# A change to a kernel

A Trainium2 kernel in Tile for eight cores. Each change is traced through the code before it is run; then its result is given, and at the end why.

## The inputs

From the reference program:

~~~python
kernel_name = 'mk_decoder_postln_d1_seqx_r4_b71158'
~~~

The reference program's inputs, by name, type and shape, before any split over the cores:

~~~text
x: bfloat16 [16, 256, 512]
ctx_2048: bfloat16 [16, 256, 512]
L0_attn_W_Q: bfloat16 [16, 512, 128]
L0_attn_W_K: bfloat16 [16, 512, 128]
L0_attn_W_V: bfloat16 [16, 512, 128]
L0_attn_W_O: bfloat16 [16, 128, 512]
L0_attn_b_Q: bfloat16 [16, 128]
L0_attn_b_K: bfloat16 [16, 128]
L0_attn_b_V: bfloat16 [16, 128]
L0_attn_b_O: bfloat16 [512]
L0_xattn_Wh: bfloat16 [4, 128, 128]
L0_xattn_wg_w: bfloat16 [512, 512]
L0_xattn_wo_w: bfloat16 [512, 512]
L0_xattn_gn_gamma: bfloat16 [512]
L0_xattn_gn_beta: bfloat16 [512]
L0_ffn_w1: bfloat16 [1408, 512]
L0_ffn_w2: bfloat16 [1408, 512]
L0_ffn_w3: bfloat16 [512, 1408]
~~~

## The kernel

This version passes the check below.

~~~python
import ml_dtypes
import numpy as np
import concourse.bass as bass
import concourse.tile as tile
from concourse import mybir
from concourse.libnrt import PhysicalAddress, get_dma_mask_from_physical, logical_to_physical_core_id
BF = mybir.dt.bfloat16
F32 = mybir.dt.float32
AF = mybir.ActivationFunctionType
OP = mybir.AluOpType
AX = mybir.AxisListType
ALL = [list(range(8))]
RANKS = ("core_a", "core_b", "hbm")
NH = 16
LAG = 3
RS = float(1.0 / np.sqrt(128.0))
def input_shard_spec():
    return {
        "x": (RANKS, None, None),
        "ctx_2048": (RANKS, None, None),
        "L0_ffn_w1": (RANKS, None),
        "L0_ffn_w2": (RANKS, None),
        "L0_ffn_w3": (RANKS, None),
    }
def _routes(arm):
    first = arm.logical - arm.logical % 8
    me = int(arm) % 128
    order = []
    for r in range(8):
        ph = logical_to_physical_core_id(first + r, arm.node_id_4, trn_type="TRN2")
        order.append((bin(get_dma_mask_from_physical(me, ph)).count("1"), r, ph))
    taken, res = 0, {}
    for _, r, ph in sorted(order):
        free = get_dma_mask_from_physical(me, ph) & ~taken
        eng = [e for e in range(16) if free >> e & 1][:2]
        m = sum(1 << e for e in eng)
        taken |= m
        pa = PhysicalAddress.from_phys(ph)
        res[r] = (pa.rid, pa.pnc, m)
    return arm.logical % 8, res
NARM = 256
def _die_routes(arm):
    first, r = arm.logical - arm.logical % 8, arm.logical % 8
    me = int(arm) % 128
    def pick(q, n, taken):
        ph = logical_to_physical_core_id(first + q, arm.node_id_4, trn_type="TRN2")
        free = get_dma_mask_from_physical(me, ph) & ~taken
        m = sum(1 << e for e in [e for e in range(16) if free >> e & 1][:n])
        pa = PhysicalAddress.from_phys(ph)
        return pa.rid, pa.pnc, m
    hop_a, taken = [pick(r ^ 4, 8, 0)], 0
    taken = hop_a[0][2]
    for q in range(4):
        hop_a.append(pick(r - r % 4 + q, 2, taken))
        taken |= hop_a[-1][2]
    hop_b, taken = [], 0
    for q in range(4):
        if q != r % 4:
            hop_b.append(pick(r - r % 4 + q, 4, taken))
            taken |= hop_b[-1][2]
    return r, hop_a, hop_b
I32 = mybir.dt.int32
NEWTON_S = 2.0 ** (-4.0 / 9.0)
NEWTON_K = float(0x5F3759DF) - (4.0 / 9.0) * 2 ** 23
def _route0(arm):
    ph = logical_to_physical_core_id(arm.logical - arm.logical % 8, arm.node_id_4, trn_type="TRN2")
    m = get_dma_mask_from_physical(int(arm) % 128, ph)
    m = sum(1 << e for e in [e for e in range(16) if m >> e & 1][:8])
    pa = PhysicalAddress.from_phys(ph)
    return pa.rid, pa.pnc, m
def _send(tc, cc, items):
    for arm in tc.SwitchCoreId([mybir.EngineType.Pool], n=NARM):
        me, res = _routes(arm)
        for k, src, dst in items:
            cc.remote_dma_fused([
                bass.RemoteDMATransfer(dma_engine_mask=m, pieces=[
                    ([a], [bass.Dst(d, rid=rid, pnc=pnc, write_sem=cc.sems[k].sem)])
                    for a, d in zip(src(r), dst(me), strict=True)])
                for r, (rid, pnc, m) in res.items()])
def _decay():
    gam = (1.0 - 2.0 ** (-5.0 - np.arange(4, dtype=np.float32))).astype(np.float32)
    idx = np.arange(256, dtype=np.float32)
    expo = idx[None, :] - idx[:, None]
    with np.errstate(over="ignore"):
        d = np.where(expo[None] <= 0, gam[:, None, None] ** expo[None], 0.0).astype(np.float32)
    return d / np.sqrt(d.sum(axis=-1, dtype=np.float32))[:, None, :]
def _decay_tables():
    d = _decay() * np.float32(RS)
    dt = d.transpose(0, 2, 1)
    e1 = dt[:, 0:128, 0:128].transpose(1, 0, 2).reshape(128, 8, 64).transpose(1, 0, 2)
    e2 = np.stack([dt[:, 0:128, 128:256], dt[:, 128:256, 128:256]], 0)
    e2 = e2.reshape(8, 128, 128)
    return np.ascontiguousarray(np.concatenate([e1, e2], axis=2), dtype=np.float32)
def _signs():
    pm = np.zeros((128, 114), dtype=ml_dtypes.bfloat16)
    for c0, n in ((0, 64), (64, 48)):
        pm[0:n, c0:c0 + n] = np.eye(n)
        pm[n:2 * n, c0:c0 + n] = -np.eye(n)
        pm[0:2 * n, 112 + (n == 48)] = np.repeat([1.0, -1.0], n)
    return pm
def kernel(tc: tile.TileContext, ins: dict, outs: list) -> None:
    nc = tc.nc
    out = outs[0]
    x, ctx = ins["x"], ins["ctx_2048"]
    WQ, WK, WV, WO = (ins["L0_attn_W_" + c] for c in "QKVO")
    vec, act, pe, pool, sp = nc.vector, nc.scalar, nc.tensor, nc.gpsimd, nc.sync
    q_i, k_i = np.arange(128)[:, None], np.arange(128)[None, :]
    tri = np.where(k_i <= q_i, 0.0, 1e5).astype(np.float32)
    mask_t = nc.inline_tensor(np.concatenate([tri, np.zeros((128, 128), np.float32), tri], 1), name="mask_t")
    id_t = nc.inline_tensor(np.eye(128, dtype=ml_dtypes.bfloat16), name="id_t")
    pm_t = nc.inline_tensor(_signs(), name="pm_t")
    dec_t = nc.inline_tensor(_decay_tables(), name="dec_t")
    with (
        tc.sbuf_pool(name="per", bufs=1) as per,
        tc.sbuf_pool(name="st", bufs=4) as stp,
        tc.psum_pool(name="ps", bufs=1) as ps,
        tc.manual_schedule(engines={mybir.EngineType.PE, mybir.EngineType.SP}),
    ):
        def T(shape, dt, name):
            return per.tile(shape, dt, name=name)
        early_cm = tc.sbuf_pool(name="early", bufs=1)
        early = early_cm.__enter__()
        def E(shape, dt, name):
            return early.tile(shape, dt, name=name)
        def mm_ps(shape=(128, 512), dt=F32):
            return ps.tile(list(shape), dt, name="mm", tag="mm", bufs=2)
        def ch_ps(shape=(128, 512), dt=F32):
            return ps.tile(list(shape), dt, name="ch", tag="ch", bufs=2)
        def sc_ps(shape=(128, 512), dt=F32):
            return ps.tile(list(shape), dt, name="sc", tag="sc", bufs=2)
        def tr_ps(shape):
            return ps.tile(list(shape), BF, name="tr", tag="tr", bufs=1)
        f4n = [0]
        def f4():
            f4n[0] += 1
            return per.tile([128, 2112], BF, name="f4", bufs=3)
        warm = E([128, 512], BF, "warm")
        vec.memset(warm[:], 0.0)
        wp = sc_ps()
        for _ in range(10):
            pe.matmul(wp[:], warm[:, 0:128], warm[:], start=True, stop=True)
        pid = nc.partition_id()
        wq, wkk, wv, bvb = {}, {}, {}, {}
        def ldw(src, h0, n, tag, bufs):
            return early.tile([128, n, 4, 128], BF, name=tag, bufs=bufs), src, h0
        def go(a, lo, hi, eng=sp):
            t, src, h0 = a
            eng.dma_start(out=t[:, lo:hi], in_=src[h0 + lo:h0 + hi].rearrange("h (p k) e -> p h (k e)", k=4))
        xb = T([128, 4, 512], BF, "xb")
        def load_x(s, eng=sp):
            for b in range(2):
                eng.dma_start(out=xb[:, 2 * b + s, :], in_=x[b, s * 128:(s + 1) * 128, :])
        def load_v(ph, g):
            a = ldw(WV, 4 * g, 4, "wv", 2)
            wv[ph, g] = a[0]
            go(a, 0, 4)
            if ph == 0:
                sp.dma_start(out=bvb[:, g * 512:(g + 1) * 512],
                             in_=ins["L0_attn_b_V"][4 * g:4 * g + 4, :].rearrange("h e -> (h e)").unsqueeze(0).to_broadcast([128, 512]))
        bvb = T([128, 2048], BF, "bvb")
        ident = T([128, 128], BF, "ident")
        msk = T([128, 384], F32, "msk")
        def load_heads(ph, h, first=False):
            a, c = ldw(WQ, h, 2, "wq", 3), ldw(WK, h, 2, "wkk", 3)
            wq[ph, h // 2], wkk[ph, h // 2] = a[0], c[0]
            if first:
                go(a, 0, 1, act)
                go(c, 0, 1)
                go(a, 1, 2, act)
                go(c, 1, 2)
            else:
                go(a, 0, 2)
                go(c, 0, 2)
        sp.dma_start(out=xb[:, 0, :], in_=x[0, 0:128, :])
        act.dma_start(out=xb[:, 2, :], in_=x[1, 0:128, :])
        sp.dma_start(out=ident[:], in_=id_t[:, :])
        load_heads(0, 0, True)
        vecs = E([40, 128], BF, "vecs")
        for n, c in enumerate("QK"):
            pool.dma_start(out=vecs[n * 16:(n + 1) * 16, :], in_=ins["L0_attn_b_" + c][:, :])
        pool.dma_start(out=vecs[32:36, :], in_=ins["L0_xattn_gn_gamma"][:].rearrange("(h e) -> h e", h=4))
        pool.dma_start(out=vecs[36:40, :], in_=ins["L0_xattn_gn_beta"][:].rearrange("(h e) -> h e", h=4))
        sp.dma_start(out=msk[:], in_=mask_t[:, :])
        load_v(0, 0)
        load_heads(0, 2)
        load_heads(0, 4)
        load_v(0, 1)
        wo = T([128, NH, 512], BF, "wo")
        w1s, w3t = f4(), f4()
        w1a = w1s[:, 0:1024].rearrange("p (n d) -> p n d", n=2)
        w1b = w1s[0:96, 1024:2048].rearrange("p (n d) -> p n d", n=2)
        w3s = w3t[:, 0:1408]
        pm = E([128, 114], BF, "pm")
        mine8 = E([128, 3, 704], BF, "mine8")
        mine = [mine8[:, n, :] for n in range(3)]
        def load_ffn():
            for n, nm in enumerate(("L0_ffn_w1", "L0_ffn_w2")):
                sp.dma_start(out=w1a[:, n, :], in_=ins[nm][0:128, :])
                for k in range(2):
                    sp.dma_start(out=w1b[48 * k:48 * k + 48, n, :], in_=ins[nm][128:176, :])
            for k in range(2):
                sp.dma_start(out=w3s[64 * k:64 * k + 64, :], in_=ins["L0_ffn_w3"][:, :])
            sp.dma_start(out=pm[:], in_=pm_t[:, :])
        cb = {}
        whx = E([128, 4, 128], BF, "whx")
        bo = T([128, 512], BF, "bo")
        wg = T([128, 4, 512], BF, "wg")
        wox = T([128, 4, 512], BF, "wox")
        dec = T([128, 192], F32, "dec")
        def load_ctx(k):
            if k == 0:
                sp.dma_start(out=whx[:], in_=ins["L0_xattn_Wh"].rearrange("h d e -> d h e"))
            cb[k] = early.tile([128, 512], BF, name="cb", bufs=2)
            b, t = divmod(k, 2)
            sp.dma_start(out=cb[k][:], in_=ctx[b, t * 128:(t + 1) * 128, :])
        def load_wo(k):
            h = k * 4
            sp.dma_start(out=wo[:, h:h + 4, :], in_=WO[h:h + 4].rearrange("h e d -> e h d"))
        def load_rest():
            sp.dma_start(out=bo[:], in_=ins["L0_attn_b_O"][:].unsqueeze(0).to_broadcast([128, 512]))
            sp.dma_start(out=dec[:], in_=dec_t[bass.ds(pid, 1)].rearrange("o p f -> (o p) f"))
        def load_gate():
            sp.dma_start(out=wg[:], in_=ins["L0_xattn_wg_w"].rearrange("(h p) d -> p h d", p=128))
            sp.dma_start(out=wox[:], in_=ins["L0_xattn_wo_w"].rearrange("(h p) d -> p h d", p=128))
        nident = E([128, 128], BF, "nident")
        vec.tensor_scalar(nident[:], ident[:], -1.0, None, OP.mult)
        ones = T([128, 128], BF, "ones")
        vec.memset(ones[:], 1.0)
        onesf = T([128, 128], F32, "onesf")
        vec.memset(onesf[:], 1.0)
        xT = early.tile([128, 4, 2, 2, 128], BF, name="xT")
        def x_trans(s, bs=(0, 1)):
            for b in bs:
                tp = ch_ps((128, 4, 128), BF)
                for dk in range(4):
                    pe.transpose(tp[:, dk, :], xb[:, 2 * b + s, dk::4], ident[:])
                if s == 0 and b == 1:
                    act.copy(xT[:, :, s, b, :], tp[:])
                else:
                    vec.tensor_copy(xT[:, :, s, b, :], tp[:])
        x_trans(0)
        tp = tr_ps((128, 40))
        pe.transpose(tp[:], vecs[:], ident[0:40, 0:40])
        vT = T([128, 40], F32, "vT")
        vec.tensor_copy(vT[:], tp[:])
        nbq = T([128, 16], F32, "nbq")
        vec.tensor_scalar(nbq[:], vT[:, 0:16], -RS, None, OP.mult)
        qT, kT, vS, zT = {}, {}, {}, {}
        def qk_proj(s, h):
            qT[s, h] = per.tile([128, 2, 128], BF, name="qT", bufs=3)
            kT[s, h] = per.tile([128, 2, 128], BF, name="kT%d" % s, bufs=3 if s else NH)
            p = mm_ps((128, 2, 256))
            for n, w in enumerate((wq, wkk)):
                for dk in range(4):
                    pe.matmul(p[:, n, :], w[s, h // 2][:, h % 2, dk, :], xT[:, dk, s, :, :], start=dk == 0, stop=dk == 3)
            for n, (t, bias, scale) in enumerate(((qT[s, h], nbq[:, h:h + 1], -RS), (kT[s, h], vT[:, 16 + h:17 + h], 1.0))):
                d = t[:].rearrange("p b q -> p (b q)")
                if h % 2 == 0:
                    act.activation(d, p[:, n, :], AF.Identity, bias=bias, scale=scale)
                else:
                    vec.tensor_scalar(d, p[:, n, :], scale, bias, OP.mult, OP.add)
        def v_proj(s, g, b):
            if b == 0:
                vS[s, g] = per.tile([128, 2, 512], BF, name="vS%d" % s, bufs=2 if s else 4)
            p = mm_ps()
            for dk in range(4):
                pe.matmul(p[:], xT[:, dk, s, b, :], wv[s, g][:, :, dk, :], start=dk == 0, stop=dk == 3)
            vec.tensor_tensor(vS[s, g][:, b, :], p[:], bvb[:, g * 512:(g + 1) * 512], OP.add)
        live = {}
        def attn_scores(s, h):
            w = 128 * (s + 1)
            lo = 128 * s
            sc = sc_ps((128, 2, 256))
            sm = stp.tile([128, 2], F32, name="sm")
            nm = stp.tile([128, 2], F32, name="nm")
            rs = stp.tile([128, 2], F32, name="rs")
            ms = per.tile([128, 2, 256], F32, name="ms", bufs=2)
            e = per.tile([128, 2, 256], BF, name="e", bufs=4)
            for b in range(2):
                for c in range(s + 1):
                    pe.matmul(sc[:, b, c * 128:(c + 1) * 128], qT[s, h][:, b, :], kT[c, h][:, b, :], start=True, stop=True)
            for b in range(2):
                vec.tensor_tensor_reduce(ms[:, b, 0:w], sc[:, b, 0:w], msk[:, lo:lo + w], 1.0, 3.0e38,
                                         OP.add, OP.min, nm[:, b:b + 1])
                act.activation(e[:, b, 0:w], ms[:, b, 0:w], AF.Exp, bias=nm[:, b:b + 1], scale=-1.0,
                               accum_out=sm[:, b:b + 1])
            vec.reciprocal(rs[:], sm[:])
            for b in range(2):
                (pool if s == 0 and h < 8 else vec).tensor_scalar(e[:, b, 0:w], e[:, b, 0:w], rs[:, b:b + 1], None, OP.mult)
            live[s, h] = e
        last = [None]
        def attn_t(s, h):
            e = live.pop((s, h))
            n = s + 1
            tp = tr_ps((128, 2, 2, 128))
            for b in range(2):
                for c in range(n):
                    pe.transpose(tp[:, c, b, :], e[:, b, c * 128:(c + 1) * 128], ident[:])
            eT = per.tile([128, 2, 2, 128], BF, name="eT", bufs=2)
            last[0] = vec.tensor_copy(eT[:, 0:n], tp[:, 0:n]).ins
            live[s, h] = eT
        def attn_z(s, h):
            eT = live.pop((s, h))
            n = s + 1
            z = ps.tile([128, 2, 128], F32, name="z", tag="z", bufs=1)
            hs = slice((h % 4) * 128, (h % 4 + 1) * 128)
            for b in range(2):
                for c in range(n):
                    pe.matmul(z[:, b, :], vS[c, h // 4][:, b, hs], eT[:, c, b, :], start=c == 0, stop=c == s)
            if h == 0:
                zT[s] = per.tile([128, NH, 2, 128], BF, name="zT", bufs=1)
            act.copy(zT[s][:, h], z[:])
        gs = E([128, 8], F32, "gs")
        w1f, w2f = T([128, 4, 1408], BF, "w1f"), T([128, 4, 1408], BF, "w2f")
        w3q = T([128, 8, 11, 64], BF, "w3q")
        gall = E([128, 8, 8], F32, "gall")
        def gamma_abs(i):
            if i == 0:
                pool.memset(gs[:], 0.0)
            if i == 0 or i == 1:
                todo = ((128, w1a[:, i, :], i),)
            elif i == 2 or i == 3:
                todo = ((48, w1b[0:48, i - 2, :], 3 + i - 2),)
            else:
                k = i - 4
                todo = ((64, w3s[0:64, 512 * k:min(1408, 512 * k + 512)], (2, 5, 6)[k]),)
            for np_, w, col in todo:
                t = early.tile([128, 512], BF, name="qa", bufs=2)
                act.activation(t[0:np_, 0:w.shape[-1]], w, AF.Abs, accum_out=gs[0:np_, col:col + 1])
        def gamma_exchange():
            with tc.collective(replica_groups=ALL, shared_outs=[gall[:]], sems=1) as cc:
                inc = cc.remote_dma_broadcast_einops(gall[:], gs[:], remote_sem=cc.sems[0], repeat="R p f -> S p R f")
                cc.wait_inc(cc.sems[0], inc, acquire=[gall[:]])
        thr, nthr = E([128, 3], F32, "thr"), E([128, 3], F32, "nthr")
        qneg = {}
        qneg = {}
        sgn = E([128, 2], F32, "sgn")
        def qt_ps(dst, w, t):
            pe.matmul(dst, w, ident[:], start=True, stop=False)
            pe.matmul(dst, t, nident[:], start=False, stop=True)
        def quantize(k):
            if k == 0:
                p = tr_ps((128, 128)).bitcast(F32) if False else mm_ps((128, 64))
                pe.matmul(p[:], onesf[:], gall[:].rearrange("p r c -> p (r c)"), start=True, stop=True)
                tot = E([128, 8], F32, "tot")
                vec.tensor_reduce(tot[:], p[:].rearrange("p (r c) -> p c r", r=8), AX.X, OP.add)
                vec.tensor_tensor(thr[:, 2:3], tot[:, 2:3], tot[:, 5:6], OP.add)
                vec.tensor_tensor(thr[:, 2:3], thr[:, 2:3], tot[:, 6:7], OP.add)
                vec.tensor_tensor(thr[:, 0:2], tot[:, 0:2], tot[:, 3:5], OP.add)
                vec.tensor_scalar(thr[:], thr[:], 0.5 / (1408.0 * 512.0), 0.5e-8, OP.mult, OP.add)
                vec.tensor_scalar(nthr[:], thr[:], -1.0, None, OP.mult)
                vec.tensor_copy(sgn[:], pm[:, 112:114])
            elif k <= 2:
                n = k - 1
                t = early.tile([128, 512], BF, name="qn%d" % n, bufs=1)
                pool.tensor_scalar(t[:], w1a[:, n, :], nthr[:, n:n + 1], None, OP.is_lt)
                pool.tensor_scalar(w1a[:, n, :], w1a[:, n, :], thr[:, n:n + 1], None, OP.is_gt)
                pool.tensor_scalar(w1b[:, n, :], w1b[:, n, :], sgn[0:96, 1:2], thr[0:96, n:n + 1], OP.mult, OP.is_gt)
                qneg[n] = t
            elif k == 3:
                pool.tensor_scalar(w3s, w3s, sgn[:, 0:1], thr[:, 2:3], OP.mult, OP.is_gt)
            elif k <= 7:
                n, d0 = (k - 4) // 2, 2 * (k % 2)
                m3 = mine[n].rearrange("p (k c) -> p k c", k=4)
                tp = ch_ps((128, 2, 176))
                for dk in range(2):
                    ds = slice((d0 + dk) * 128, (d0 + dk + 1) * 128)
                    qt_ps(tp[:, dk, 0:128], w1a[:, n, ds], qneg[n][:, ds])
                    pe.matmul(tp[:, dk, 128:176], w1b[:, n, ds], pm[0:96, 64:112], start=True, stop=True)
                act.copy(m3[:, d0:d0 + 2, :], tp[:])
            elif k <= 9:
                lo, hi = (0, 6) if k == 8 else (6, 11)
                tp = ch_ps((128, 6, 64))
                for j in range(lo, hi):
                    pe.matmul(tp[:, j - lo, :], w3s[:, j * 128:(j + 1) * 128], pm[:, 0:64], start=True, stop=True)
                act.copy(mine[2].rearrange("p (j c) -> p j c", j=11)[:, lo:hi, :], tp[:, 0:hi - lo, :])
        qc = {}
        def quant_pieces(n, m):
            w = (w1f, w2f, w3q)[n]
            if n == 2:
                return [w[:, m].rearrange("p j c -> p (j c)")]
            return [w[:, dk, m * 176:(m + 1) * 176] for dk in range(4)]
        def quant_mine(n):
            return [mine[n]] if n == 2 else [mine[n][:, dk * 176:(dk + 1) * 176] for dk in range(4)]
        def quant_hop(h):
            if h == 0:
                qc["cm"] = tc.collective(replica_groups=ALL, shared_outs=[w1f[:], w2f[:], w3q[:]], sems=6)
                qc["cc"] = qc["cm"].__enter__()
            cc = qc["cc"]
            for arm in tc.SwitchCoreId([mybir.EngineType.Pool], n=NARM):
                me, hop_a, hop_b = _die_routes(arm)
                for n in range(3):
                    src = quant_mine(n) if h == 0 else quant_pieces(n, me ^ 4)
                    dst = quant_pieces(n, me if h == 0 else me ^ 4)
                    cc.remote_dma_fused([
                        bass.RemoteDMATransfer(dma_engine_mask=m, pieces=[
                            ([a], [bass.Dst(d, rid=rid, pnc=pnc, write_sem=cc.sems[3 * h + n].sem)])
                            for a, d in zip(src, dst, strict=True)])
                        for rid, pnc, m in (hop_b if h else hop_a)])
            for n, t in enumerate((w1f, w2f, w3q)):
                cc.wait_inc(cc.sems[3 * h + n], 12 if h else 16, acquire=[t[:]])
            if h == 1:
                qc["cm"].__exit__(None, None, None)
        cT = E([128, 4, 512], BF, "cT")
        gT = T([128, 4, 512], BF, "gT")
        vx = T([128, 2, 2, 4, 128], BF, "vx")
        whT = E([128, 4, 128], BF, "whT")
        mw = E([128, 4, 128], BF, "mw")
        def ctx_side(i):
            if i == -1:
                tp = ch_ps((128, 4, 128), BF)
                for h in range(4):
                    pe.transpose(tp[:, h, :], whx[:, h, :], ident[:])
                vec.tensor_copy(whT[:], tp[:])
            if i == 0:
                p = ch_ps((128, 4, 128))
                for h in range(4):
                    pe.matmul(p[:, h, :], whT[:, h, :], whT[:, h, :], start=True, stop=True)
                vec.tensor_copy(mw[:], p[:])
            if 1 <= i < 5:
                tt = i - 1
                tp = ch_ps((128, 4, 128), BF)
                for h in range(4):
                    pe.transpose(tp[:, h, :], cb[tt][:, h * 128:(h + 1) * 128], ident[:])
                vec.tensor_copy(cT[:, :, tt * 128:(tt + 1) * 128], tp[:])
            if 5 <= i < 9:
                h = i - 5
                p = ch_ps()
                pe.matmul(p[:], mw[:, h, :], cT[:, h, :], start=True, stop=True)
                act.copy(gT[:, h, :], p[:])
            if 9 <= i < 13:
                tt = i - 9
                p = ch_ps((128, 4, 128))
                for h in range(4):
                    pe.matmul(p[:, h, :], cT[:, h, tt * 128:(tt + 1) * 128], whx[:, h, :], start=True, stop=True)
                act.copy(vx[:, tt // 2, tt % 2], p[:])
        mhalf = T([128, 2], F32, "mhalf")
        vec.memset(mhalf[:], -0.5)
        def rstd_of(mv, eps, n, on_pool=False):
            if on_pool:
                ve = stp.tile([128, n], F32, name="ve")
                vec.tensor_scalar(ve[:], mv[:, :, 1], eps, None, OP.add)
                r = stp.tile([128, n], F32, name="rstd")
                pool.tensor_tensor(r[:], ve[:], mhalf[:, 0:n], OP.pow)
                return r
            ve = stp.tile([128, n], F32, name="ve")
            vec.tensor_scalar(ve[:], mv[:, :, 1], eps, None, OP.add)
            r = stp.tile([128, n], F32, name="rstd")
            vec.tensor_scalar(r[:].bitcast(I32), ve[:].bitcast(I32), -0.5, NEWTON_K, OP.mult, OP.add)
            sc = NEWTON_S
            for _ in range(2):
                t = stp.tile([128, n], F32, name="nt")
                if n == 1:
                    vec.scalar_tensor_tensor(t[:], r[:], ve[:], r[:], OP.mult, OP.mult)
                else:
                    vec.tensor_tensor(t[:], r[:], r[:], OP.mult)
                    vec.tensor_tensor(t[:], t[:], ve[:], OP.mult)
                vec.scalar_tensor_tensor(r[:], t[:], -3.0 * sc * sc, r[:], OP.add, OP.mult)
                sc = -2.0 * sc ** 3
            return r
        def ln_stats(mv, k, src):
            st6 = stp.tile([128, 6], F32, name="st6")
            vec.bn_stats(st6[:], src)
            vec.bn_aggr(mv[:, k, :], st6[:])
        def ln_apply(dst, src, mv, rstd, k, on_act):
            if on_act:
                nb = stp.tile([128, 1], F32, name="nb")
                vec.scalar_tensor_tensor(nb[:], mv[:, k, 0:1], -1.0, rstd[:, k:k + 1], OP.mult, OP.mult)
                act.activation(dst, src, AF.Identity, bias=nb[:], scale=rstd[:, k:k + 1])
            else:
                vec.tensor_scalar(dst, src, mv[:, k, 0:1], rstd[:, k:k + 1], OP.subtract, OP.mult)
        def layernorm(dst, src, eps=1e-5, on_act=False, on_pool=False):
            mv = stp.tile([128, 1, 2], F32, name="mv")
            ln_stats(mv, 0, src)
            ln_apply(dst, src, mv, rstd_of(mv, eps, 1, on_pool), 0, on_act)
        x1 = f4()[:, 0:2048].rearrange("p (s b d) -> p s b d", s=2, b=2)
        x1T = f4()[:, 0:2048].rearrange("p (k s b d) -> p k s b d", k=4, s=2, b=2)
        wT = f4()[:, 0:2048].rearrange("p (k s d) -> p k s d", k=4, s=2)
        x2 = T([128, 2, 2, 512], BF, "x2")
        x2T = x1T
        wTb = T([128, 4, 2, 256], BF, "wTb")
        id2 = T([128, 128], BF, "id2")
        vec.tensor_scalar(id2[:], ident[:], 2.0, None, OP.mult)
        fin = x1
        xr = xb
        def fold_bo():
            vec.tensor_tensor(xr[:], xb[:], bo[:].unsqueeze(1).to_broadcast([128, 4, 512]), OP.add)
        def transp(dst, src, on_act=True):
            tp = ch_ps((128, 4, 128), BF)
            for h in range(4):
                pe.transpose(tp[:, h, :], src[:, h * 128:(h + 1) * 128], ident[:])
            if on_act:
                act.copy(dst, tp[:])
            else:
                vec.tensor_copy(dst, tp[:])
        op = {}
        def oproj(s, b, lo=0, hi=NH):
            if lo == 0:
                op[s, b] = mm_ps()
                pe.matmul(op[s, b][:], ident[:], xr[:, 2 * b + s, :], start=True, stop=False)
            p = op[s, b]
            for h in range(lo, hi):
                pe.matmul(p[:], zT[s][:, h, b, :], wo[:, h, :], start=False, stop=h == NH - 1)
            if hi == NH:
                with tc.high_priority():
                    layernorm(x1[:, s, b, :], p[:], on_act=b == s, on_pool=s == 1)
        def x1_trans(s, b):
            transp(x1T[:, :, s, b, :], x1[:, s, b, :], on_act=b == 0)
        ex, aS, oS = {}, {}, {}
        def s_partial(s):
            nb = 1 + s
            w = 512 * nb
            sp_b = per.tile([128, 8, 128], BF, name="spb", bufs=1)
            rcv = per.tile([128, 8, 128], BF, name="rcv", bufs=1)
            flat = sp_b[:].rearrange("p r f -> p (r f)")
            for tb in range(nb):
                p = ch_ps((128, 4, 128))
                for h in range(4):
                    for b in range(2):
                        pe.matmul(p[:, h, :], gT[:, h, b * 256 + tb * 128:b * 256 + (tb + 1) * 128],
                                  x1T[:, h, s, b, :], start=b == 0, stop=b == 1)
                cp = vec.tensor_copy if tb else act.copy
                cp(flat[:, tb * 512:(tb + 1) * 512], p[:].rearrange("p h s -> p (h s)"))
            f = w // 8
            ex[s] = flat, rcv
        def s_send(s):
            f = 64 * (1 + s)
            flat, rcv = ex[s]
            rf = rcv[:].rearrange("p r f -> p (r f)")
            with tc.collective(replica_groups=ALL, shared_outs=[rcv[:]], sems=1) as cc:
                _send(tc, cc, [(0, lambda r: [flat[:, r * f:(r + 1) * f]], lambda m: [rf[:, m * f:(m + 1) * f]])])
                cc.wait_inc(cc.sems[0], 16, acquire=[rcv[:]])
        def s_reduce(s):
            f = 64 * (1 + s)
            rcv = ex[s][1][:].rearrange("p r f -> p (r f)")
            am = per.tile([128, 128], BF, name="am", bufs=1)
            aa = per.tile([128, 1024], BF, name="aa", bufs=1)
            sm = per.tile([128, 128], F32, name="ssum", bufs=1)
            p = ch_ps((128, 128))
            for r in range(8):
                pe.matmul(p[:, 0:f], ident[:], rcv[:, r * f:(r + 1) * f], start=r == 0, stop=r == 7)
            d = dec[:, 0:64] if s == 0 else dec[:, 64:192]
            vec.tensor_tensor(sm[:, 0:f], p[:, 0:f], d, OP.mult)
            sa = per.tile([128, 128], F32, name="sabs", bufs=1)
            vec.tensor_scalar(sa[:, 0:f], sm[:, 0:f], 1.0, None, OP.max)
            vec.scalar_tensor_tensor(am[:, 0:f], sm[:, 0:f], -1.0, sa[:, 0:f], OP.mult, OP.max)
            ex[s] = am, aa
        def s_gather(s):
            f = 64 * (1 + s)
            am, aa = ex[s]
            with tc.collective(replica_groups=ALL, shared_outs=[aa[:]], sems=1) as cc:
                _send(tc, cc, [(0, lambda r: [am[:, 0:f]], lambda m: [aa[:, m * f:(m + 1) * f]])])
                cc.wait_inc(cc.sems[0], 16, acquire=[aa[:]])
            aS[s] = aa[:]
        def w_gate(s, db):
            p = mm_ps((128, 2, 256))
            for d2 in range(2):
                for h in range(4):
                    pe.matmul(p[:, d2, :], wg[:, h, (db + d2) * 128:(db + d2 + 1) * 128],
                              x1T[:, h, s, :, :], start=h == 0, stop=h == 3)
            act.activation(wT[:, db:db + 2, s, :], p[:], AF.Relu)
            for h in range(db, db + 2):
                act.activation(wTb[:, h, s, :], wT[:, h, s, :], AF.Identity, scale=vT[:, 36 + h:37 + h])
                vec.tensor_scalar(wT[:, h, s, :], wT[:, h, s, :], vT[:, 32 + h:33 + h], None, OP.mult)
        def x_o(s):
            oh = [ch_ps((128, 2, 2, 128)) if s == 0 else sc_ps((128, 2, 2, 128)) for _ in range(2)]
            for h in range(4):
                for tb in range(2):
                    if s == 0:
                        lh = aS[0][:, h * 128:(h + 1) * 128] if tb == 0 else ones[:]
                    else:
                        lh = aS[1][:, tb * 512 + h * 128:tb * 512 + (h + 1) * 128]
                    pe.matmul(oh[h // 2][:, h % 2], lh, vx[:, :, tb, h, :], start=tb == 0, stop=tb == 1)
            oS[s] = oh
        yns, mvs = {}, {}
        def x_norm(s):
            oh = oS[s]
            mv = stp.tile([128, 2, 2], F32, name="mv2")
            for b in range(2):
                st12 = stp.tile([128, 2, 6], F32, name="st12")
                for hp in range(2):
                    vec.bn_stats(st12[:, hp, :], oh[hp][:, :, b, :])
                vec.bn_aggr(mv[:, b, :], st12[:].rearrange("p a b -> p (a b)"))
            rstd = rstd_of(mv, 1e-3, 2, s == 1)
            for b in (1, 0):
                yn = per.tile([128, 4, 128], BF, name="yn", bufs=2)
                for hp in range(2):
                    ln_apply(yn[:, 2 * hp:2 * hp + 2, :], oh[hp][:, :, b, :], mv, rstd, b, b == 1)
                yns[s, b] = yn
        gp = {}
        def x_gate(s, bs0=(0, 1)):
            if bs0[0] == 0:
                gp[s] = per.tile([128, 4, 2, 128], BF, name="pT", bufs=1)
            pT = gp[s]
            for b in bs0:
                yT = ch_ps((128, 4, 128), BF)
                for h in range(4):
                    pe.transpose(yT[:, h, :], yns[s, b][:, h, :], ident[:])
                yg = per.tile([128, 4, 128], BF, name="yg", bufs=2)
                bs = slice(b * 128, (b + 1) * 128)
                vec.tensor_tensor(yg[:], yT[:], wT[:, :, s, bs], OP.mult)
                vec.tensor_tensor(pT[:, :, b, :], yg[:], wTb[:, :, s, bs], OP.add)
        xo = {}
        def x_out(s, bs0=(0, 1)):
            pT = gp[s]
            if bs0[0] == 0:
                xo[s] = stp.tile([128, 2, 2], F32, name="mv2")
            mv = xo[s]
            pp = {}
            for b in bs0:
                p = pp[b] = ch_ps()
                pe.matmul(p[:], ident[:], x1[:, s, b, :], start=True, stop=False)
                for h in range(4):
                    pe.matmul(p[:], pT[:, h, b, :], wox[:, h, :], start=False, stop=h == 3)
                if s:
                    layernorm(x2[:, s, b, :], p[:], on_act=b == 1, on_pool=True)
                else:
                    ln_stats(mv, b, p[:])
            if s == 0:
                rstd = rstd_of(mv, 1e-5, 2)
                for b in (1, 0):
                    ln_apply(x2[:, s, b, :], pp[b][:], mv, rstd, b, b == 1)
        def x2_trans(s, bs0=(0, 1)):
            for b in bs0:
                transp(x2T[:, :, s, b, :], x2[:, s, b, :], on_act=b == 0)
        def wsl(w, dk, j):
            return w[:, dk, j * 128:(j + 1) * 128]
        hT, th = {}, []
        def hid(dst, p0, p1, shape):
            t = late.tile(shape, F32, name="th", bufs=3)
            tt = t[:] if len(shape) == 2 else t[:, 0:p0.shape[1]]
            act.activation(tt, p0, AF.Tanh, scale=0.5)
            last[0] = vec.scalar_tensor_tensor(dst, tt, 1.0, p1, OP.add, OP.mult).ins
        def ffn_a(j0, j1):
            for j in range(j0, j1):
                if j % 2 == 0:
                    hT[0, j // 2] = late.tile([128, 2, 256], BF, name="hA", bufs=6)
                p = sc_ps((128, 2, 256)) if j < 4 else mm_ps((128, 2, 256))
                for n, w in enumerate((w1f, w2f)):
                    for dk in range(4):
                        pe.matmul(p[:, n, :], wsl(w, dk, j), x2T[:, dk, 0, :, :], start=dk == 0, stop=dk == 3)
                hid(hT[0, j // 2][:, j % 2, :], p[:, 0, :], p[:, 1, :], [128, 256])
        def ffn_b(b, lo=0, hi=11):
            for j0 in range(lo, hi, 2):
                nj = min(2, 11 - j0)
                if j0 % 4 == 0:
                    hT[1 + b, j0 // 4] = late.tile([128, 4, 128], BF, name="hB", bufs=6)
                p = ch_ps((128, 2, 2, 128)) if b == 0 and j0 < 8 else mm_ps((128, 2, 2, 128))
                for jj in range(nj):
                    for n, w in enumerate((w1f, w2f)):
                        for dk in range(4):
                            pe.matmul(p[:, n, jj, :], wsl(w, dk, j0 + jj), x2T[:, dk, 1, b, :], start=dk == 0, stop=dk == 3)
                hid(hT[1 + b, j0 // 4][:, j0 % 4:j0 % 4 + nj, :], p[:, 0, 0:nj], p[:, 1, 0:nj], [128, 2, 128])
        fo = {}
        def ffn_out(s, b, lo=0, hi=11):
            if lo == 0:
                fo[s, b] = sc_ps() if s else mm_ps()
                pe.matmul(fo[s, b][:], id2[:], x2[:, s, b, :], start=True, stop=False)
            p = fo[s, b]
            for j in range(lo, hi):
                lh = hT[0, j // 2][:, j % 2, b * 128:(b + 1) * 128] if s == 0 else hT[1 + b, j // 4][:, j % 4, :]
                pe.matmul(p[:], lh, w3q[:, :, j, :], start=False, stop=j == 10)
            if hi == 11 and s == 1:
                ln3(s, b)
        def ln3(s, b):
            layernorm(fin[:, s, b, :], fo[s, b][:], 4e-5, on_pool=s == 1 and b == 1)
        def emit(cc, pieces):
            for arm in tc.SwitchCoreId([mybir.EngineType.Pool], n=NARM):
                me, res = _routes(arm)
                rid, pnc, m = _route0(arm)
                for s, b in pieces:
                    k = 2 * s + b
                    d = ev[k][me // 4][:, me % 4, :]
                    if me:
                        cc.remote_dma_fused([bass.RemoteDMATransfer(
                            dma_engine_mask=m, srcs=[fin[:, s, b, :]],
                            dsts=[bass.Dst(d, rid=rid, pnc=pnc, write_sem=cc.sems[k + (k == 3 and me > 3)].sem)])])
                    elif k == 3:
                        cc.wait_entry_barrier(synchronizes=[fin[:, s, b, :]])
                        cc.wait_inc(cc.sems[3], 3 * 8, acquire=[ev[k][0]])
                        cc.wait_inc(cc.sems[4], 4 * 8, acquire=[ev[k][1]])
                    else:
                        cc.wait_entry_barrier(synchronizes=[fin[:, s, b, :]])
                        cc.wait_inc(cc.sems[k], 7 * 8, acquire=[ev[k][0], ev[k][1]])
        def store(pieces):
            ov = out.rearrange("(r b) s d -> s r b d", b=2)
            with tc.If(pid == 0):
                for s, b in pieces:
                    k = 2 * s + b
                    sl = slice(s * 128, (s + 1) * 128)
                    sp.dma_start(out=ov[sl, 0, b, :], in_=fin[:, s, b, :])
                    sp.dma_start(out=ov[sl, 1:4, b, :], in_=ev[k][0][:, 1:4, :])
                    act.dma_start(out=ov[sl, 4:8, b, :], in_=ev[k][1])
        def hp(f, *a):
            with tc.high_priority():
                return f(*a)
        def step(g):
            if 0 <= g - LAG < 2 * NH:
                attn_t(*divmod(g - LAG, NH))
            if g < 2 * NH:
                qk_proj(*divmod(g, NH))
            if 0 <= g - 1 < 2 * NH:
                attn_scores(*divmod(g - 1, NH))
            q, r = divmod(g - 1, 4)
            if 0 <= q < 8 and r < 2:
                v_proj(q // 4, q % 4, r)
            if 0 <= g - LAG < 2 * NH:
                attn_z(*divmod(g - LAG, NH))
            if g % 2 == 0 and g // 2 + 3 < NH:
                k = g // 2 + 3
                load_heads(k // 8, 2 * (k % 8))
            if g % 4 == 3 and g // 4 + 2 < 8:
                k = g // 4 + 2
                load_v(k // 4, k % 4)
        def drain(g):
            attn_t(*divmod(g - LAG, NH))
            if g == 32:
                attn_scores(1, NH - 1)
                oproj(1, 0, 0, 13)
            if g == 33:
                oproj(1, 1, 0, 13)
            if g == 34:
                for b in range(2):
                    oproj(1, b, 13, 15)
            attn_z(*divmod(g - LAG, NH))
        loads = {0: load_ffn, 4: lambda: load_ctx(0), 5: lambda: load_ctx(1), 7: lambda: load_x(1),
                 8: lambda: load_wo(0),
                 9: lambda: load_wo(1), 11: lambda: load_wo(2), 12: lambda: load_wo(3), 13: load_rest,
                 16: load_gate}
        plan = {
            4: [(gamma_abs, 0)], 5: [(gamma_abs, 1)], 6: [(gamma_abs, 2)], 7: [(gamma_abs, 3)],
            8: [(gamma_abs, 4)], 9: [(gamma_abs, 5)], 10: [(gamma_abs, 6), (gamma_exchange,)],
            12: [(quantize, 0), (quantize, 1), (quantize, 2), (quantize, 3), (x_trans, 1, (0,))],
            13: [(x_trans, 1, (1,))], 14: [(quantize, 4)], 15: [(quantize, 5)],
            16: [(quantize, 6), (fold_bo,)], 17: [(quantize, 7)],
            18: [(oproj, 0, 0), (oproj, 0, 1)],
            19: [(x1_trans, 0, 0)], 20: [(x1_trans, 0, 1)],
            21: [(hp, s_partial, 0), (s_send, 0)],
            22: [(quantize, 8), (w_gate, 0, 0)], 23: [(quantize, 9), (w_gate, 0, 2)],
            24: [(hp, s_reduce, 0), (s_gather, 0)], 25: [(quant_hop, 0)],
            26: [(x_o, 0), (x_norm, 0)],
            28: [(quant_hop, 1)], 29: [(x_gate, 0, (0,))], 30: [(x_gate, 0, (1,))], 31: [(x_out, 0)],
        }
        for g in range(2 * NH):
            step(g)
            if g in loads:
                loads[g]()
            for f, *a in plan.get(g, ()):
                f(*a)
            if 7 <= g < 21:
                ctx_side(g - 8)
                if g in (9, 10):
                    load_ctx(g - 7)
        early_cm.__exit__(None, None, None)
        late_cm = tc.sbuf_pool(name="late", bufs=1, reuse_waits="tile")
        late = late_cm.__enter__()
        for g in range(2 * NH, 2 * NH + LAG):
            drain(g)
        hp(x2_trans, 0)
        oproj(1, 0, 15)
        ffn_a(0, 1)
        oproj(1, 1, 15)
        ffn_a(1, 3)
        hp(x1_trans, 1, 0)
        hp(x1_trans, 1, 1)
        ffn_a(3, 4)
        hp(s_partial, 1)
        s_send(1)
        w_gate(1, 0)
        w_gate(1, 2)
        ffn_a(4, 6)
        hp(s_reduce, 1)
        s_gather(1)
        ffn_a(6, 10)
        hp(x_o, 1)
        hp(x_norm, 1)
        ffn_a(10, 11)
        ffn_out(0, 0)
        hp(x_gate, 1, (0,))
        hp(x_gate, 1, (1,))
        ffn_out(0, 1, 0, 3)
        hp(x_out, 1, (0,))
        hp(x_out, 1, (1,))
        ffn_out(0, 1, 3)
        hp(x2_trans, 1, (0,))
        ev = {}
        for k in range(4):
            ev[k] = [late.tile([128, 4, 512], BF, name="ev%d%d" % (k, n))[:] for n in range(2)]
        with tc.collective(replica_groups=ALL, shared_outs=[a for k in range(4) for a in ev[k]], sems=5) as cc:
            ffn_b(0, 0, 2)
            hp(x2_trans, 1, (1,))
            ln3(0, 0)
            ln3(0, 1)
            ffn_b(0, 2)
            emit(cc, [(0, 0), (0, 1)])
            ffn_out(1, 0)
            ffn_b(1)
            emit(cc, [(1, 0)])
            ffn_out(1, 1)
            emit(cc, [(1, 1)])
        store([(0, 0), (0, 1), (1, 0), (1, 1)])
        late_cm.__exit__(None, None, None)
~~~

## The check

Each version is built for the chip and then run in the instruction-level simulator with its race detector on. The run must end, and the outputs must be finite and agree with the reference within bounds. A version can fail by a data race, a semaphore race, a deadlock, NaN or inf, wrong values, a read of memory that it has not written, or a refusal by the build. The simulator fills memory that was never written with NaN and refuses most reads of bytes that still belong to an earlier tile. Tile gives a tile its slot at its first write; tiles of one tag take their slots in the order in which the code first writes them, while other ready work may be reordered; a deadlock over slots is found when the kernel is built.

## Change 1, to the kernel above

~~~diff
--- before.py
+++ after.py
@@ -286,7 +286,7 @@
                                accum_out=sm[:, b:b + 1])
             vec.reciprocal(rs[:], sm[:])
             for b in range(2):
-                (pool if s == 0 and h < 8 else vec).tensor_scalar(e[:, b, 0:w], e[:, b, 0:w], rs[:, b:b + 1], None, OP.mult)
+                vec.tensor_scalar(e[:, b, 0:w], e[:, b, 0:w], rs[:, b:b + 1], None, OP.mult)
             live[s, h] = e
         last = [None]
         def attn_t(s, h):
@@ -731,10 +731,10 @@
             4: [(gamma_abs, 0)], 5: [(gamma_abs, 1)], 6: [(gamma_abs, 2)], 7: [(gamma_abs, 3)],
             8: [(gamma_abs, 4)], 9: [(gamma_abs, 5)], 10: [(gamma_abs, 6), (gamma_exchange,)],
             12: [(quantize, 0), (quantize, 1), (quantize, 2), (quantize, 3), (x_trans, 1, (0,))],
-            13: [(x_trans, 1, (1,))], 14: [(quantize, 4)], 15: [(quantize, 5)],
-            16: [(quantize, 6), (fold_bo,)], 17: [(quantize, 7)],
+            13: [(x_trans, 1, (1,))],
+            15: [(fold_bo,)], 16: [(quantize, 4)], 17: [(quantize, 5)],
             18: [(oproj, 0, 0), (oproj, 0, 1)],
-            19: [(x1_trans, 0, 0)], 20: [(x1_trans, 0, 1)],
+            19: [(x1_trans, 0, 0), (quantize, 6)], 20: [(x1_trans, 0, 1), (quantize, 7)],
             21: [(hp, s_partial, 0), (s_send, 0)],
             22: [(quantize, 8), (w_gate, 0, 0)], 23: [(quantize, 9), (w_gate, 0, 2)],
             24: [(hp, s_reduce, 0), (s_gather, 0)], 25: [(quant_hop, 0)],
~~~

### Trace

1. Hunk by hunk.
 - `attn_scores`: the scaling of `e[:, b, 0:w]` by `rs` is always on `vec`; for s=0, h<8 it was on `pool`. It touches `e` (tag e, bufs 4), `rs`, and the DVE and Pool streams.
 - `plan`: `quantize` 4 and 5 move from g=14, 15 to 16, 17; `fold_bo` moves from 16 to 15. `quantize` 6 and 7 move from 16, 17 to 19, 20, each listed after an `x1_trans`. It touches PSUM tag ch (bufs 2), `w1a`/`w1b`, which are views of an f4 tile (bufs 3), `qneg`, `pm`, `mine8`, `xb`/`xr` and `bo`.

2. Scaling on `vec`. The operands are a [128, w] bf16 `e` in SBUF and a [128,1] F32 scalar `rs[:, b:b+1]`. The same expression already ran on `vec` for h>=8, so the form is legal. In and out are the same bytes at the same addresses. `vec.reciprocal(rs[:], sm[:])` precedes it on the same engine, and Tile tracks that dependency and adds the wait. No hand-written semaphore rode on the Pool instruction. This closes.

3. `fold_bo` at 15. It reads `xb` and `bo` and writes `xr`, which is `xb`. `bo` is written by `load_rest` at g=13. `xb` for s=1 comes from `load_x(1)` at g=7. The last transposes that need the unfolded `xb` are `x_trans(1, (1,))` at g=13. Its first reader is `oproj(0, ...)` at 18. Order is preserved by the code at 13 < 15 < 18.

4. `quantize` 4 and 5 at 16, 17. They read `w1a[:, 0]`, `w1b`, `qneg[0]` and `pm`, all set by g=12. They write `mine[0]`, read only by `quant_hop(0)` at g=25. Each takes one ch tile whose reader is `act.copy(m3[...], tp[:])`, dependent on nothing late. `ctx_side` at 16 and 17 (i=8, 9) takes ch afterwards, each drained by an act copy. No hold arises here.

5. `quantize` 6 and 7 and the f4 tag. Creation order is `w1s, w3t = f4(), f4()`, then `x1`, `x1T`, `wT`, all on a tag with `bufs=3`. First writes come in code order: `w1s` and `w3t` at g=0 (`load_ffn`), `x1` at g=18 (layernorm in `oproj`), `x1T` at g=19 (`transp` in `x1_trans(0,0)`). At that time the three slots hold `w1s`, `w3t` and `x1`. Who frees one for `x1T`? `w1s` is released after its last accessor. `w3t` is last read by `quantize(9)` at 23. `x1` lives to the end as `fin`.
 Before the change `w1s` was last read by `quantize(7)` at 17, ahead of 19. Now its last readers are `quantize(6)` at 19 and `quantize(7)` at 20, through `qt_ps(tp[:, dk, 0:128], w1a[:, n, ds], ...)` and `w1b[:, n, ds]`.

6. Is this only a delay? PE is in `manual_schedule`, so its stream keeps code order. ch slots by hand, from g=19:
 - `x1_trans(0,0)`: transposes fill ch slot A. Its reader, `act.copy(dst, tp[:])` into `x1T`, needs an f4 slot, so A stays held.
 - `quantize(6)`: takes slot B, `act.copy` to `mine[1]` drains it, B free.
 - `ctx_side(11)`: takes B, copied to `vx`, B free.
 - g=20 `step`: uses mm, sc, tr, z; no ch.
 - `x1_trans(0,1)`: takes B. Its reader is `vec.tensor_copy` into `x1T` (`on_act=b == 0` is false), also without a slot. B is held.
 - `quantize(7)`: `ch_ps((128, 2, 176))` needs a third slot; the tag has `bufs=2`.

7. The cycle: `quantize(7)` matmuls wait for a ch slot; the ch slots wait for the copies into `x1T`; `x1T` waits for an f4 slot; the earliest f4 slot, `w1s`, waits for those same matmuls. Can `w3t` help? `quantize(8)` and `quantize(9)` come later on PE, at 22 and 23, behind the blocked matmuls. Can reordering on ACT or DVE help? The blocked copies have no destination whichever order those engines take. The cycle holds on every schedule.

8. As a comparison, `wT` is first written at 22 while `quantize(9)` reads `w3t` at 23. There the held tile is one mm tile; `qk_proj` at 23 uses the other mm slot and `quantize(9)` uses ch, so PE reaches it. That case has slack that the new one lacks.

9. Weighing: the scaling and `fold_bo` hunks are sound. The moved `quantize` 6 and 7 create a certain cycle over f4 and ch slots, which should be found when the kernel is built, before any run. The forecast is a deadlock.

Verdict before the run: it deadlocks (chance of passing: 4 in 100).

### Result

The version deadlocked.

~~~text
concourse.bass_interp.DeadlockException: Deadlock detected!
Tile f4_212 (needed by I-1274, InstTensorCopy from kernel.py::493) is waiting for a slot of tag 'f4' (without tag= or offset=, a tile's tag is its name) of pool 'per' (bufs=3); all of that tag's slots are held by f4_162, f4_163, f4_211.
Tile wq_1332 (needed by I-1334, InstDMACopy from kernel.py::148) is waiting for a slot of tag 'wq' (without tag= or offset=, a tile's tag is its name) of pool 'early' (bufs=3); all of that tag's slots are held by wq_1023, wq_1145, wq_936.
Tile ch_1342 (needed by I-1343, InstMatmult from kernel.py::339) is waiting for a slot of tag 'ch' (without tag= or offset=, a tile's tag is its name) of pool 'ps' (bufs=2); all of that tag's slots are held by ch_1269, ch_1336.
If the tiles on a line above must be live at the same time, raise bufs= for their tag or give some of them another tag.
Core 0, ins I-1335, InstDMACopy from kernel.py::148 deadlocked waiting for instruction I-1334, InstDMACopy from kernel.py::148 to start in instruction I-1335
Core 0, ins I-1344, InstMatmult from kernel.py::340 deadlocked waiting for instruction I-1343, InstMatmult from kernel.py::339 to start in instruction I-1344
Core 0, ins I-1345, InstMatmult from kernel.py::369 deadlocked waiting for instruction I-1344, InstMatmult from kernel.py::340 to start in instruction I-1345
Core 0, ins I-1346, InstMatmult from kernel.py::339 deadlocked waiting for instruction I-1345, InstMatmult from kernel.py::369 to start in instruction I-1346
Core 0, ins I-1346, InstMatmult from kernel.py::339 deadlocked waiting for instruction I-1344, InstMatmult from kernel.py::340 to start in instruction I-1346
Core 0, ins I-1347, InstMatmult from kernel.py::340 deadlocked waiting for instruction I-1345, InstMatmult from kernel.py::369 to start in instruction I-1347
Core 0, ins I-1347, InstMatmult from kernel.py::340 deadlocked waiting for instruction I-1344, InstMatmult from kernel.py::340 to start in instruction I-1347
[cut]
~~~

## Trying a fix

Steps 5 to 7 found this fault: f4_212 is `x1T`, blocked behind f4_162, f4_163 and f4_211; ch_1342 is the tile of `quantize(7)`, blocked by ch_1269 and ch_1336. Both readers of `w1s` must precede `x1_trans(0,0)` on PE; more f4 slots would cost space.

~~~diff
--- before.py
+++ after.py
@@ -735,5 +735,5 @@
             15: [(fold_bo,)], 16: [(quantize, 4)], 17: [(quantize, 5)],
             18: [(oproj, 0, 0), (oproj, 0, 1)],
-            19: [(x1_trans, 0, 0), (quantize, 6)], 20: [(x1_trans, 0, 1), (quantize, 7)],
+            19: [(quantize, 6), (quantize, 7), (x1_trans, 0, 0)], 20: [(x1_trans, 0, 1)],
             21: [(hp, s_partial, 0), (s_send, 0)],
             22: [(quantize, 8), (w_gate, 0, 0)], 23: [(quantize, 9), (w_gate, 0, 2)],
~~~

The matmuls of `quantize(6)` and `quantize(7)` now precede the transposes on PE, and their two ch tiles drain into `mine[1]` without an f4 slot. The slot of `w1s` is then free for `x1T`. Three ch tiles follow in one g, each drained in turn. `wT` still waits for `quantize(9)`, exactly as in the passing version; a second hidden hold is the remaining, small risk. Chance of passing: 93 in 100.

The patched version passed the check.

The run passed, so the new order in g=19 cures the fault for the check; the patched version was not run on a chip. It gives up `quantize(7)` at g=20. "must precede" is too strong: one ch slot stays free between `x1_trans(0,0)` and `x1_trans(0,1)`, where both could stand. "Three ch tiles" is four with `ctx_side(11)`. No run tested the `vec` and `fold_bo` hunks alone.

## Why change 1 failed

A tile gets its slot at its first write, by the check's stated rules, and the slot is free only after the holder's last access, which the message bears out. Before the change `quantize(7)` stood at g=17, ahead of the first write of `x1T` at g=19, so `w1s` was already releasable. After it, `quantize(7)` stood behind the transposes of `x1_trans(0,1)`. Those transposes were not blocked: they filled the second `ch` slot, and both `ch` slots stayed held by tiles whose copies into `x1T` had no f4 slot. PE keeps code order under `manual_schedule`, so the matmuls of `quantize(7)` could not be brought forward.

On a chip. The build stops while the instructions are being ordered, so no program exists and nothing reaches a chip.

The trace in hindsight. Steps 5 to 7 decided it, and they hold: the f4 creation order, the ch slot count through g=19 and g=20, and the closed cycle. The message names three f4 holders and two ch holders, which bears out step 6's count that the ch tiles of `quantize(6)` and `ctx_side(11)` drained in between. Step 8's slack for `wT` agrees with the original kernel and the patched version passing. The `vec` scaling and the `fold_bo` move are unchanged in the patched version.

To carry over. When the last reader of a tile in a shared tag moves later in a fixed-order stream, check whether a later tile of that tag is first written before it. If so, count the slots of any tag, in PSUM or SBUF, that stay held by instructions waiting for that slot, and see whether the stream can still reach the moved reader with the slots left.
